# A change to a kernel

A Trainium2 kernel in raw Bass. Each change is traced through the code before it is run; then its result is given, and at the end why.

## The inputs

From the reference program:

~~~python
kernel_name = 'mk_adj_preln_d2_adj_r2_5b7474'
_drawn_inputs = setup_inputs
def setup_inputs(seed: int=0):
    np.random.seed(seed)
    _w = jnp.asarray
    def _rec_inputs():
        import jax
        import jax.numpy as jnp
        _gk = jax.random.key(seed)
        x = -0.000929 + 1 * jax.random.normal(jax.random.fold_in(_gk, 1), (4096, 128), jnp.float32)
        _w = (1.0 + jnp.arange(4096, dtype=jnp.float32)) ** (-0.5)
        _w = _w / _w.mean()
        _pij = jnp.clip(0.000976562 * _w[:, None] * _w[None, :], 0.0, 1.0)
        _a = jax.random.uniform(jax.random.fold_in(_gk, 2), (4096, 4096)) < _pij
        adj = _a.astype(jnp.int32)
        return (x, adj)
    x, adj = _rec_inputs()
    def _L0_gnn_setup():
        import jax, jax.numpy as jnp
        import numpy as np
        NEG_INF = -9000000000000000.0
        ALPHA = 0.2
        key = jax.random.key(seed)
        k1, k2, k3, k4 = jax.random.split(key, 4)
        N, F_IN, H, D = (4096, 128, 4, 32)
        h = jax.random.normal(k1, (N, F_IN), dtype=jnp.float32)
        adj = jax.random.randint(k2, (N, N), 0, 2, dtype=jnp.int32)
        W = jax.random.normal(k3, (F_IN, H * D), dtype=jnp.float32) * (1.0 / np.sqrt(F_IN))
        a = jax.random.normal(k4, (1, H, 2 * D), dtype=jnp.float32)
        return {'h': h, 'adj': adj, 'W': W, 'a': a}
    _L0_gnn_all = _L0_gnn_setup()
    _L0_gnn_in = {k: v for k, v in _L0_gnn_all.items() if k in ('W', 'a')}
    del _L0_gnn_all
    def _L1_gnn_setup():
        import jax, jax.numpy as jnp
        import numpy as np
        from jax import lax
        N = 4096
        D = 128
        CHUNK = 128
        key = jax.random.key(seed)
        k1, k2 = jax.random.split(key)
        x = jax.random.normal(k1, (N, D), dtype=jnp.float32)
        adj = jax.random.randint(k2, (N, N), 0, 2, dtype=jnp.int32)
        return {'x': x, 'adj': adj}
    _L1_gnn_all = _L1_gnn_setup()
    _L1_gnn_in = {k: v for k, v in _L1_gnn_all.items() if k in ()}
    del _L1_gnn_all
    return {'x': x, 'adj': adj, 'L0_gnn_W': _L0_gnn_in['W'], 'L0_gnn_a': _L0_gnn_in['a']}
def setup_inputs(seed=0):
    import zlib
    import numpy as np
    out = dict(_drawn_inputs(seed))
    spreads = {}
    factors = {}
    for name, (base, spread) in spreads.items():
        noise = np.random.default_rng([zlib.crc32(name.encode()), seed]).standard_normal(out[name].shape)
        drawn = base * np.exp(spread * noise) if base else spread * noise
        out[name] = jnp.asarray(drawn.astype(out[name].dtype))
    for name, factor in factors.items():
        out[name] = (out[name] * factor).astype(out[name].dtype)
    return out
~~~

## The kernel

This version passes the check below. Parts that the changes do not touch are left out, as marked.

~~~python
from contextlib import ExitStack
import concourse.bass as bass
from concourse import mybir
F32 = mybir.dt.float32
I32 = mybir.dt.int32
I16 = mybir.dt.int16
BF16 = mybir.dt.bfloat16
F16 = mybir.dt.float16
ALU = mybir.AluOpType
ACT = mybir.ActivationFunctionType
AX = mybir.AxisListType.X
P = 128
# ... lines 13 to 16 left out
    def __init__(self, eng, sem, base=0):
        self.eng, self.sem, self.base, self.n = eng, sem, base, 0
    def step(self, ins):
        self.n += 1
        ins.then_inc(self.sem, 1)
        self.eng.wait_ge(self.sem, self.base + self.n)
def general_path(nc, x, adj, W, a, out):
    N, D = x.shape
    H = a.shape[1]
    HD = a.shape[2] // 2
    T = N // P
    TG = 4
    NGRP = T // TG
    WX = D + 2 * H
    x_v = x.rearrange("(t p) d -> p t d", p=P)
    out_v = out.rearrange("(t p) d -> p t d", p=P)
    with ExitStack() as top:
        def sb(name, shape, dt=F32):
            return top.enter_context(nc.sbuf_tensor(name, shape, dt))
        ps = top.enter_context(nc.psum_tensor("ps", [P, 8, 512], F32))
        ident = sb("ident", [P, P])
        wx = sb("wx", [P, WX])
# ... lines 39 to 41 left out
        xs = sb("xs", [P, T, D])
        hn = sb("hn", [P, T, D])
        hT = sb("hT", [P, N])
        whx = sb("whx", [P, T, WX])
# ... lines 46 to 59 left out
                def sem(name):
                    return ctx.enter_context(nc.semaphore(f"{tag}_{name}"))
# ... lines 62 to 163 left out
                def sem(name):
                    return ctx.enter_context(nc.semaphore(f"g0_{name}"))
# ... lines 166 to 242 left out
        def dense_max():
            with ExitStack() as ctx:
                def sem(name):
                    return ctx.enter_context(nc.semaphore(f"g1_{name}"))
                NB = 4
# ... lines 248 to 277 left out
                def _(pe):
                    pe.wait_ge(copied, N + NB)
                    for t in range(T):
                        if t >= 4:
                            pe.wait_ge(summed, t - 3)
                        nc.tensor.transpose(ps[:, t % 4, 0:P], outT[:, t * P:(t + 1) * P], ident[:, :]).then_inc(tr_done, 1)
# ... lines 284 to 287 left out
def edge_batches(tiles):
# ... lines 289 to 298 stand in the diff
BITS = 8
# ... lines 300 to 302 left out
        self.batches = edge_batches(tiles)
        self.units = [u for b in self.batches for u in b]
        self.n, self.nb = len(self.units), len(self.batches)
        self.unit0, self.size, self.at, self.block0, self.free_after = [], [], [], [], []
        self.off = []
        self.unit_block0 = []
        n = un = 0
        for k, batch in enumerate(self.batches):
# ... lines 311 to 329 left out
        for k, batch in enumerate(self.batches):
# ... lines 331 to 336 left out
        self.last = [max(i for i in range(self.n) if self.units[i][0] == t) for t in range(tiles)]
        self.batch_of_unit = [k for k, b in enumerate(self.batches) for _ in b]
    def steps(self, k):
        u = self.batches[min(k, self.nb - 1)][0]
        return u[4] - 1 if flat(u) else 0
    def wide(self, k):
        return self.batches[min(k, self.nb - 1)][0][3] + 7 + self.steps(k)
    def whole(self, k):
        return [] if k == 0 or not 0 <= k < self.nb else [0, 1] if k == 1 else [k]
    def tiles(self, k):
        return sorted({u[0] for j in self.whole(k) for u in self.batches[j]})
def edge_path(nc, x, adj, W, a, out, top, missed):
    N, D = x.shape
    H = a.shape[1]
    HD = a.shape[2] // 2
    T = N // P
    WX = D + 2 * H
    C = N // BITS
    plan = Plan(T)
# ... lines 356 to 374 stand in the diff
    kq = sb("kq", [P, NB])
    last_q = sb("last_q", [P, NB])
    keep = sb("keep", [P, NB])
    def edge_attention():
      with ExitStack() as ctx:
        def sbl(name, shape, dt=F32):
            return ctx.enter_context(nc.sbuf_tensor(name, shape, dt))
        def sem(name):
            return ctx.enter_context(nc.semaphore(name))
        U = max(len(b) for b in plan.batches)
        XW = max(len(b) * plan.wide(k) for k, b in enumerate(plan.batches))
        SK = max(sum(u[5] for u in b) * b[0][3] for b in plan.batches)
        UK = max(len(b) * b[0][3] for b in plan.batches)
        SIZE = max(plan.size)
        adjt = sbl("adjf", [P, NA, N // 2], I32)
        adjb = sbl("adjb", [P, 2, N], BF16)
# ... lines 391 to 397 stand in the diff
        hTb = OQ[:, 0:8, :]
        whx = OQ[:, 24:24 + -(-T * WX // P), :].rearrange("p a b -> p (a b)")[:, 0:T * WX].rearrange("p (t w) -> p t w", w=WX)
        tri = sbl("tri", [P, P])
# ... lines 401 to 404 left out
        maskk = sbl("maskk", [P, BITS], I32)
# ... lines 406 to 426 stand in the diff
        em = sbl("em", [P, UK, H])
# ... lines 428 to 434 left out
        none = sbl("none", [P, T])
        ag = sbl("ag", [P, U, D + H])
# ... lines 437 to 452 stand in the diff
        adj_in = [sem(f"adj_in{b}") for b in range(NA)]
        adj_bf, packed, words_used = sem("adj_bf"), sem("packed"), sem("words_used")
        consts, pchain, chain = sem("consts"), sem("pchain"), sem("chain")
        packw_ready, wx_ready = sem("packw_ready"), sem("wx_ready")
        var0_ready, rstd0_ready, c0_ready = sem("var0_ready"), sem("rstd0_ready"), sem("c0_ready")
        tr0_done, hT_ready, mm0_done, whx_ready = sem("tr0_done"), sem("hT_ready"), sem("mm0_done"), sem("whx_ready")
# ... lines 459 to 470 stand in the diff
        oq_n = [0]
        for k in range(NBT):
            oq_n.append(oq_n[-1] + -(-plan.size[k] // 8))
        gat_need, tot = [], [0, 0]
# ... lines 475 to 492 stand in the diff
            if k < 0:
                return plan.last[0] + 1
            tiles = sum(TAKE[:k]) + (TAKE[k] * (j + 1) // POINTS if k < len(TAKE) else 0)
            return plan.last[min(tiles, T - 1)] + 1
        def words_free(k, j):
            n = taken(k, j)
            return min(max([t for t in range(T) if plan.last[t] < n], default=-1) + 2, T - 1)
# ... lines 500 to 517 left out
        def _(pool):
# ... lines 519 to 522 left out
            nc.gpsimd.memset(half[:, :], -0.5).then_inc(consts, 1)
            for k in range(BITS):
                nc.gpsimd.memset(maskk[:, k:k + 1], (1 << (9 + k)) + C - 1).then_inc(consts, 1)
            nc.gpsimd.iota(cnum[:, :], pattern=[[1, C]], base=0, channel_multiplier=0,
                           allow_small_or_imprecise_dtypes=True).then_inc(consts, 1)
# ... lines 528 to 535 stand in the diff
                           allow_small_or_imprecise_dtypes=True).then_inc(consts, 1)
            nc.gpsimd.memset(avg[:, :], 1.0 / N).then_inc(consts, 1)
            ch.step(nc.gpsimd.memset(tri[:, :], 1.0))
            nc.gpsimd.affine_select(out=tri[:, :], in_=tri[:, :], compare_op=ALU.is_gt, fill=0.0,
                                    base=0, pattern=[[1, P]], channel_multiplier=-1).then_inc(consts, 1)
            pool.wait_ge(consts, NCONST)
            for c in range(4):
# ... lines 543 to 547 left out
                nc.gpsimd.tensor_tensor(rstd[:, g], veps[:, g], half[:, g], ALU.pow).then_inc(rstd0_ready, 1)
            for g in range(1, T // 4):
                pool.wait_ge(whx_ready, 4 * g + 4)
# ... lines 551 to 565 stand in the diff
                        pool.wait_ge(agg_done, plan.tiles(plan.free_after[k])[-1] + 1)
# ... lines 567 to 578 left out
        def _(act):
# ... lines 580 to 587 left out
            def wh_out(g):
# ... lines 589 to 591 left out
                for k in range(4):
                    t = 4 * g + k
                    w = ps[:, 2 + 2 * (g % 2) + k // 2, (k % 2) * WX:(k % 2 + 1) * WX]
# ... lines 595 to 601 stand in the diff
                    if g >= 2:
# ... lines 603 to 608 left out
                    wh_out(g - 1)
# ... lines 610 to 616 stand in the diff
                while converted < min(last, T - 1):
                    converted += 1
                    convert(converted)
# ... lines 620 to 640 stand in the diff
                for j in plan.whole(k - 2):
                    act.wait_ge(d_ready, j + 1)
                    bl = slice(plan.at[j], plan.at[j] + plan.size[j])
                    nc.scalar.activation(G[:, bl, D:D + H], dq[:, bl, :], ACT.Exp).then_inc(p_ready, 1)
# ... lines 645 to 651 left out
                if k == 1:
                    act.wait_ge(wh_stored, 16 * (T // 4))
                    act.wait_ge(mean_done, 1)
                    nc.scalar.copy(mwh[:, 0:D], ps[:, 7, 0:D]).then_inc(mean_ready, 1)
# ... lines 656 to 671 stand in the diff
                pe.wait_ge(adj_bf, 2 * t + 2)
# ... lines 673 to 709 left out
            pe.wait_ge(whx_ready, T)
            packs = 0
            def pack_to(last):
                nonlocal packs
# ... lines 714 to 726 stand in the diff
                    nblk = 0
                    for j in plan.whole(k - 2):
                        for u, unit in enumerate(plan.batches[j]):
                            for b in range(unit[5]):
                                last = nc.tensor.matmul(ps[:, 4, nblk * 12:nblk * 12 + 12], Rm[:, plan.at[j] + plan.off[j][u] + b, :],
                                                        m3[:, (k + 1) % 2, u if k > 3 else 0, :, :].rearrange("p a h -> p (a h)"),
                                                        start=True, stop=True)
# ... lines 734 to 748 stand in the diff
                        if n >= 2:
                            pe.wait_ge(oq_ready, n - 1)
# ... lines 751 to 758 left out
                if 0 <= k - 1 < NBT:
# ... lines 760 to 762 left out
                    pe.wait_ge(oq_ready, oq_n[j + 1])
                    for u, unit in enumerate(plan.batches[j]):
                        for b in range(unit[5]):
                            o = plan.off[j][u] + b
# ... lines 767 to 774 stand in the diff
                              for u, unit in enumerate(plan.batches[j]) if unit[0] == t for b in range(unit[5])]
# ... lines 776 to 778 left out
                    if t == 0:
# ... lines 780 to 786 stand in the diff
            step = ch.step
            V = nc.vector
            def mark(ins):
                ch.n += 1
                ins.then_inc(chain, 1)
                return ch.n
            def need(n):
                dve.wait_ge(chain, n)
            def apart(ins):
                n = mark(ins)
                yield
                need(n)
# ... lines 799 to 802 left out
            def spread(ap, n, k):
                return ap.rearrange("p (b o) -> p b o", o=1).broadcast_to([P, n, k])
# ... lines 805 to 830 left out
            dve.wait_ge(consts, NCONST)
            words_at = {}
            def take_words(k, j):
                for v in range(0 if k < 0 else taken(k, j - 1), taken(k, j)):
                    t, r, F, _, GR, _ = plan.units[v]
# ... lines 836 to 843 stand in the diff
            def extract(k):
                batch = plan.batches[k]
                nu, K, GR = len(batch), batch[0][3], batch[0][4]
                wdk = wd[:, plan.word_at[plan.unit0[k]]:][:, 0:nu * 8 * GR].rearrange("p (u w) -> p u w", u=nu)
# ... lines 848 to 853 stand in the diff
                            n = mark(V.max(wsel[:, u * K + 8 * q:u * K + 8 * q + 8], wdk[:, u, :]))
# ... lines 855 to 869 left out
                yield from apart(V.tensor_tensor(cnd.rearrange("p (k b) -> p k b", b=BITS), spread(wi[:, 0:nu * K], nu * K, BITS),
                                     maskk[:, :].rearrange("p (o k) -> p o k", o=1).broadcast_to([P, nu * K, BITS]), ALU.bitwise_and))
# ... lines 872 to 878 stand in the diff
                        n = mark(V.max(Xk[:, u, 8 * q:8 * q + 8], cnd[:, c0:c1]))
# ... lines 880 to 891 left out
                mark(V.tensor_copy(Xk[:, :, K + 2], rown[:, :].broadcast_to([P, nu])))
# ... lines 893 to 969 stand in the diff
                    ub = slice(plan.block0[k] + plan.off[k][u], plan.block0[k] + plan.off[k][u] + unit[5])
# ... lines 971 to 973 left out
                eqk = eq[:, k % 2, 0:S * K].rearrange("p (b k) -> p b k", b=S)
# ... lines 975 to 1002 stand in the diff
# ... lines 1003 to 1005 left out
                eqk = eq[:, k % 2, 0:S * K].rearrange("p (b k o) -> p b k o", b=S, o=1).broadcast_to([P, S, K, H])
# ... lines 1007 to 1034 left out
            def less_max(k):
                dve.wait_ge(mback_done, k)
                n0 = 0
                for j in plan.whole(k):
# ... lines 1039 to 1043 left out
                    V.tensor_scalar(dq[:, at, :], dq[:, at, :], 0.0, None, ALU.min).then_inc(d_ready, 1)
                    n0 += S
            def weigh(k):
# ... lines 1047 to 1054 stand in the diff
                        last = V.tensor_tensor(g, g, G[:, bl, D:D + H].rearrange("p b (h o) -> p b h o", o=1).broadcast_to(
                            [P, unit[5], H, HD]), ALU.mult)
                        if k > 1 or (j == 1 and u == len(plan.batches[1]) - 1):
                            last.then_inc(g_ready, 1)
# ... lines 1059 to 1072 left out
            def finish_rest(k):
# ... lines 1074 to 1088 left out
                V.tensor_scalar(veps[:, g], agg[:, g, 1], EPS, None, ALU.add).then_inc(var1_ready, 1)
# ... lines 1090 to 1095 stand in the diff
                together(*when(new, extract, k), *when(plan.tiles(k - 4), finish_rest, k - 4))
# ... lines 1097 to 1110 left out
    def edge_max():
      with ExitStack() as ctx:
        def sbl(name, shape, dt=F32):
            return ctx.enter_context(nc.sbuf_tensor(name, shape, dt))
        def sem(name):
            return ctx.enter_context(nc.semaphore(name))
# ... lines 1117 to 1123 left out
        S = sbl("S", [P, 5, P])
# ... lines 1125 to 1195 left out
        def _(dve):
# ... lines 1197 to 1202 left out
            for n in range(NB + 7):
# ... lines 1204 to 1218 left out
                if m in LASTB:
# ... lines 1220 to 1223 left out
                    if F > 1:
                        if r == 0:
                            last = V.tensor_copy(pl[:, 0, :], o)
                        else:
                            last = V.tensor_tensor(pl[:, 0, :], pl[:, 0, :], o, ALU.max)
# ... lines 1229 to 1272 left out
~~~

## The check

Each version is built for the chip and then run in the instruction-level simulator with its race detector on. The run must end, and the outputs must be finite and agree with the reference within bounds. A version can fail by a data race, a semaphore race, a deadlock, NaN or inf, wrong values, a read of memory that it has not written, or a refusal by the build. The simulator fills memory that was never written with NaN and refuses most reads of bytes that still belong to an earlier tile.

## Change 1, to the kernel above

~~~diff
--- before.py
+++ after.py
@@ -289,10 +289,9 @@
     blocks = {1: 11, 2: 8, 3: 7, 4: 6, 5: 6}
     def unit(t):
         b = blocks.get(t, 5 if t < 10 else 4 if t < 18 else 3)
-        K, GR = (24, 8) if t < 4 else (32, 4) if t < 6 else (24, 3) if t < 12 else (16, 2)
-        return (t, 0, 1, K, GR, b)
+        return (t, 0, 1, 24 if t < 4 else 16, 8 if t < 4 else 4 if t < 11 else 2, b)
     hubs = [(0, r, 8, 32, 4, 3) for r in range(8)]
-    cuts = [1, 2, 4, 6, 9, 12, 17, 23, 29, tiles]
+    cuts = [1, 2, 4, 7, 11, 16, 22, 28, tiles]
     return [hubs[0:4], hubs[4:8]] + [[unit(t) for t in range(a, b)] for a, b in zip(cuts, cuts[1:])]
 def flat(unit):
     return unit[2] == 1 and unit[3] == 8 * unit[4]
@@ -356,19 +355,22 @@
     RING = plan.ring
     NV, NB, NBT = plan.n, plan.blocks, plan.nb
     MAXB = max(g[5] for g in plan.units)
+    ROWS = (1 << 8 + BITS) + C
     NA = 4
-    wh_table = nc.dram_tensor("wh_table", [N, WX], F32).ap()
-    h1_table = nc.dram_tensor("h1_table", [N, D], F32).ap()
+    wh_table = nc.dram_tensor("wh_table", [ROWS, WX], F32).ap()
+    h1_table = nc.dram_tensor("h1_table", [ROWS, D], F32).ap()
     x_v = x.rearrange("(t p) d -> p t d", p=P)
-    wh_v = wh_table.rearrange("(t p) d -> p t d", p=P)
-    h1_v = h1_table.rearrange("(t p) d -> p t d", p=P)
+    def in_table(table, t0, t1):
+        row = (1 << 9 + t0 * P // C) + t0 * P % C
+        return table[row:row + (t1 - t0) * P, :].rearrange("(t p) d -> p t d", p=P)
     out_v = out.rearrange("(t p) d -> p t d", p=P)
     def sb(name, shape, dt=F32):
         return top.enter_context(nc.sbuf_tensor(name, shape, dt))
     ps = top.enter_context(nc.psum_tensor("psf", [P, 8, 512], F32))
     ident = sb("identf", [P, P])
     identb = sb("identb", [P, P], BF16)
-    iota = sb("iota", [P, MAXB * P], I16)
+    iota = sb("iota", [P, P], I16)
+    zero = sb("zero", [1, WX])
     xs = sb("xsf", [P, T, D])
     idx = sb("idx", [P, NB], I32)
     meta = sb("meta", [P, NB, 3])
@@ -391,7 +393,8 @@
         Rm = sbl("Rm", [P, RING, P], BF16)
         OQ = sbl("OQ", [P, RING, P])
         G = sbl("G", [P, RING, WX])
-        near = sbl("near", [P, 2, MAXB * P], I16)
+        near = sbl("near", [P, 2, MAXB * P], F16)
+        iota2 = sbl("iota2", [P, MAXB * P], I16)
         slots = sbl("slots", [P, 32], I16)
         hn = G[:, 0:T, 0:D]
         whsum = G[:, 40:44, 0:D]
@@ -406,21 +409,20 @@
         qpos = sbl("qpos", [P, MAXB])
         rown = sbl("rown", [P, 1])
         X = sbl("X", [P, 2, XW])
-        Xr = sbl("Xr", [P, XW])
-        Xb = sbl("Xb", [P, 3, XW], BF16)
-        s_all = sbl("s_all", [P, T, H])
+        Xb = sbl("Xb", [P, 2, XW], BF16)
+        s3 = sbl("s3", [P, 3, T, H], BF16)
+        s3b = sbl("s3b", [P, U, H], BF16)
         wd = sbl("wd", [P, plan.word_room])
         wi = sbl("wi", [P, UK], I32)
         cand = sbl("cand", [P, UK * BITS], I32)
         valid = sbl("valid", [P, 3, UK])
-        some = sbl("some", [P, U])
+        mid = sbl("mid", [P, U])
+        half_n = sbl("half_n", [P, U])
         part = sbl("part", [P, max(len(b) * b[0][4] for b in plan.batches)])
-        place = sbl("place", [P, max(plan.size[k] * plan.steps(k) for k in range(plan.nb))])
+        place = sbl("place", [P, max(plan.size[k] * max(1, plan.steps(k)) for k in range(plan.nb))])
         slot_q = sbl("slot_q", [P, SIZE])
-        ends = sbl("ends", [P, 2, U])
         eq = sbl("eq", [P, 2, SK], BF16)
         sq = sbl("sq", [P, RING, H])
-        jq = sbl("jq", [P, 5, SIZE])
         e = sbl("e", [P, RING, H])
         dq = sbl("dq", [P, RING, H])
         E2 = sbl("E2", [P, SK * H])
@@ -437,16 +439,16 @@
         den = sbl("den", [P, U, H])
         hp = sbl("hp_f", [P, U, D])
         ex = sbl("ex", [P, U, D])
+        dnone = sbl("dnone", [P, 2, P])
         h1b = sbl("h1b", [P, 2, U, D])
         mwh = sbl("mwh", [P, D + H])
-        dnone = sbl("dnone", [P, 2, P])
         stats = sbl("stats", [P, T, 6])
         agg = sbl("agg", [P, T, 2])
         veps = sbl("veps", [P, T])
         rstd = sbl("rstd", [P, T])
         half = sbl("half", [P, T])
         bias = sbl("bias", [P, T])
-        wx = OQ[:, 12:14, :].rearrange("p a b -> p (a b)")[:, 0:WX]
+        wx = OQ[:, 60:62, :].rearrange("p a b -> p (a b)")[:, 0:WX]
         abc = OQ[:, 8:10, :].rearrange("p a b -> p (a b)")
         wa = OQ[:, 10:12, :].rearrange("p a b -> p (a b)").rearrange("p (h s d) -> p h s d", h=H, s=2)
         w_in, x_in = sem("w_in"), [sem(f"x_in{c}") for c in range(4)]
@@ -459,12 +461,13 @@
         wh_stored, ident_ready, summed, c0_pool = sem("wh_stored"), sem("ident_ready"), sem("summed"), sem("c0_pool")
         mean_done, mean_ready, s_copied = sem("mean_done"), sem("mean_ready"), sem("s_copied")
         x_ready, off_done, r_ready, xb_ready = sem("x_ready"), sem("off_done"), sem("r_ready"), sem("xb_ready")
-        sel_done, oqt_done, oq_ready, idx_ready = sem("sel_done"), sem("oqt_done"), sem("oq_ready"), sem("idx_ready")
+        mid_ready, near_ready, zeroed = sem("mid_ready"), sem("near_ready"), sem("zeroed")
+        none_ready, dnone_ready = sem("none_ready"), sem("dnone_ready")
+        sel_read, sel_done, oqt_done, oq_ready, idx_ready = sem("sel_read"), sem("sel_done"), sem("oqt_done"), sem("oq_ready"), sem("idx_ready")
         gathered = [sem(f"gathered{b}") for b in range(2)]
         e2_ready, rowe_done, max_ready, mback_done = sem("e2_ready"), sem("rowe_done"), sem("max_ready"), sem("mback_done")
         d_ready, p_ready, g_ready, agg_done = sem("d_ready"), sem("p_ready"), sem("g_ready"), sem("agg_done")
-        none_ready, dnone_ready = sem("none_ready"), sem("dnone_ready")
-        ag_ready, g_pool = sem("ag_ready"), sem("g_pool")
+        ag_ready = sem("ag_ready")
         hp_ready, ex_ready, var1_ready, rstd1_ready = sem("hp_ready"), sem("ex_ready"), sem("var1_ready"), sem("rstd1_ready")
         h1_ready, h1_stored = sem("h1_ready"), [sem(f"h1_stored{b}") for b in range(2)]
         block = ctx.enter_context(nc.Block("edges0"))
@@ -475,18 +478,18 @@
         for k in range(NBT):
             tot[k % 2] += 16 * plan.size[k]
             gat_need.append(tot[k % 2])
+        def chunks(f):
+            tl = plan.tiles(f)
+            cuts = sorted({tl[0], tl[-1] + 1} | {t for t in tl if t % 4 == 0})
+            return list(zip(cuts, cuts[1:]))
+        h1_sent, sent = {}, [16, 0]
+        for f in range(NBT):
+            if plan.tiles(f):
+                sent[f % 2] += 16 * len(chunks(f))
+                h1_sent[f] = sent[f % 2]
         POINTS = 4
         POOL_LN = T // 8 - 1
-        NCONST = 1 + BITS + 7 + 1
-        def pool_tiles(k):
-            tl = plan.tiles(k)
-            return tl[:len(tl) // 2] if len(tl) > 2 else []
-        weighed_at, weighed_by = {}, [0, 0]
-        for k in range(NBT):
-            for t in plan.tiles(k):
-                by = int(t in pool_tiles(k))
-                weighed_by[by] += 1
-                weighed_at[t] = ([g_ready, g_pool][by], weighed_by[by])
+        NCONST = 1 + BITS + 8 + 1
         TAKE = [2, 2, 3, 3, 3, 4, 5, 5]
         TAKE += [T - 1 - sum(TAKE)]
         def taken(k, j):
@@ -528,8 +531,11 @@
             nc.gpsimd.memset(ones_b[:, :], 1.0).then_inc(consts, 1)
             nc.gpsimd.iota(qpos[:, :], pattern=[[P, MAXB]], base=0, channel_multiplier=1,
                            allow_small_or_imprecise_dtypes=True).then_inc(consts, 1)
-            nc.gpsimd.iota(iota[:, :], pattern=[[1, MAXB * P]], base=1, channel_multiplier=0,
+            nc.gpsimd.iota(iota[:, :], pattern=[[1, P]], base=1, channel_multiplier=0,
                            allow_small_or_imprecise_dtypes=True).then_inc(consts, 1)
+            nc.gpsimd.iota(iota2[:, :], pattern=[[2, MAXB * P]], base=1, channel_multiplier=0,
+                           allow_small_or_imprecise_dtypes=True).then_inc(consts, 1)
+            nc.gpsimd.memset(zero[:, :], 0.0).then_inc(zeroed, 1)
             nc.gpsimd.iota(slots[:, :], pattern=[[1, 32]], base=0, channel_multiplier=0,
                            allow_small_or_imprecise_dtypes=True).then_inc(consts, 1)
             nc.gpsimd.iota(rown[:, :], pattern=[[0, 1]], base=1, channel_multiplier=1,
@@ -551,15 +557,8 @@
                 nc.gpsimd.tensor_tensor(whsum, whx[:, 0:4, 0:D] if g == 1 else whsum, whx[:, 4 * g:4 * g + 4, 0:D], ALU.add
                                         ).then_inc(summed, 1)
                 pool.wait_ge(summed, g)
-            pool.wait_ge(wh_stored, 16 * (T // 4))
+            pool.wait_ge(wh_stored, 16 * (T // 4) + 16)
             for k in range(NBT + 4):
-                for u, t in enumerate(pool_tiles(k - 2)):
-                    pool.wait_ge(p_ready, k - 1)
-                    at = plan.at[k - 2] + plan.off[k - 2][u]
-                    n = plan.batches[k - 2][u][5]
-                    g = G[:, at:at + n, 0:D].rearrange("p b (h d) -> p b h d", h=H)
-                    nc.gpsimd.tensor_tensor(g, g, G[:, at:at + n, D:D + H].rearrange("p b (h o) -> p b h o", o=1).broadcast_to(
-                        [P, n, H, HD]), ALU.mult).then_inc(g_pool, 1)
                 if k < NBT:
                     pool.wait_ge(idx_ready, k + 1)
                     if plan.free_after[k] >= 0:
@@ -595,7 +594,10 @@
                     nc.scalar.activation(whx[:, t, :], w, ACT.Copy, scale=rstd[:, t:t + 1]).then_inc(whx_ready, 1)
             def store_wh(g):
                 act.wait_ge(whx_ready, 4 * g + 4)
-                act.dma_start(wh_v[:, 4 * g:4 * g + 4, :], whx[:, 4 * g:4 * g + 4, :]).then_inc(wh_stored, 16)
+                act.dma_start(in_table(wh_table, 4 * g, 4 * g + 4), whx[:, 4 * g:4 * g + 4, :]).then_inc(wh_stored, 16)
+            act.wait_ge(zeroed, 1)
+            act.dma_start(wh_table[0:1, :], zero[:, :]).then_inc(wh_stored, 16)
+            act.dma_start(h1_table[0:1, :], zero[:, 0:D]).then_inc(h1_stored[0], 16)
             for g in range(T // 4 + 1):
                 if g < T // 4:
                     act.wait_ge(tr0_done, g + 1)
@@ -610,7 +612,6 @@
                 if g >= 2:
                     store_wh(g - 2)
             store_wh(T // 4 - 1)
-            nc.scalar.copy(s_all[:, :, :], whx[:, :, D + H:D + 2 * H]).then_inc(s_copied, 1)
             converted = 0
             def convert_to(last):
                 nonlocal converted
@@ -620,21 +621,18 @@
             convert_to(words_free(-1, POINTS - 1) + 2)
             for k in range(NBT + 4):
                 convert_to(words_free(k, 0) + 2)
-                f = k - 4
-                tl = plan.tiles(f)
-                if tl:
-                    act.wait_ge(rstd1_ready, f)
-                    if f >= 3:
-                        act.wait_ge(h1_stored[f % 2], 16 * ((f - 1) // 2))
-                    for j, t in enumerate(tl):
-                        nc.scalar.activation(h1b[:, f % 2, j, :], xs[:, t, :], ACT.Relu, bias=bias[:, t:t + 1],
-                                             scale=rstd[:, t:t + 1]).then_inc(h1_ready, 1)
-                    act.wait_ge(h1_ready, tl[-1] + 1)
-                    act.dma_start(h1_v[:, tl[0]:tl[-1] + 1, :], h1b[:, f % 2, 0:len(tl), :]).then_inc(h1_stored[f % 2], 16)
+                for u in range(len(plan.batches[k]) if k < NBT else 0):
+                    n, B = plan.unit0[k] + u, plan.batches[k][u][5]
+                    act.wait_ge(mid_ready, k + 1)
+                    if n >= 2:
+                        act.wait_ge(r_ready, n - 1)
+                    nc.scalar.activation(near[:, n % 2, 0:B * P], iota2[:, 0:B * P], ACT.Abs, bias=mid[:, u:u + 1], scale=0.5).then_inc(near_ready, 1)
                 if k < NBT:
                     for j in range(0, plan.size[k], 8):
                         nb = min(8, plan.size[k] - j)
                         act.wait_ge(oqt_done, oq_n[k] + j // 8 + 1)
+                        if k == 0 and j == 0:
+                            act.wait_ge(s_copied, 1)
                         nc.scalar.copy(OQ[:, plan.at[k] + j:plan.at[k] + j + nb, :],
                                        ps[:, 5 - 2 * ((oq_n[k] + j // 8) % 2), :].bitcast(BF16)[:, 0:nb * P].rearrange("p (b q) -> p b q", q=P)
                                        ).then_inc(oq_ready, 1)
@@ -656,16 +654,31 @@
                 for j, t in enumerate(plan.tiles(k - 2)):
                     if j == 0:
                         act.wait_ge(none_ready, k - 2)
-                    if t >= 2:
-                        act.wait_ge(agg_done, t - 1)
-                    nc.scalar.activation(dnone[:, t % 2, :], ident[:, :], ACT.Copy, scale=none[:, t:t + 1]).then_inc(dnone_ready, 1)
+                        for i in plan.tiles(k - 2)[:2]:
+                            if i >= 2:
+                                act.wait_ge(agg_done, i - 1)
+                            nc.scalar.activation(dnone[:, i % 2, :], ident[:, :], ACT.Copy, scale=none[:, i:i + 1]).then_inc(dnone_ready, 1)
                     act.wait_ge(agg_done, t + 1)
+                    if t + 2 in plan.tiles(k - 2):
+                        nc.scalar.activation(dnone[:, t % 2, :], ident[:, :], ACT.Copy, scale=none[:, t + 2:t + 3]).then_inc(dnone_ready, 1)
                     if k - 3 >= 1:
                         act.wait_ge(hp_ready, k - 3)
                     nc.scalar.copy(ag[:, j, :], ps[:, 6 + t % 2, 0:D + H]).then_inc(ag_ready, 1)
                 convert_to(words_free(k, 3) + 2)
-            for b in range(2):
-                act.wait_ge(h1_stored[b], 16 * len(range(2 - b, NBT, 2)))
+                f = k - 4
+                tl = plan.tiles(f)
+                if tl:
+                    act.wait_ge(rstd1_ready, f)
+                    if f >= 3:
+                        act.wait_ge(h1_stored[f % 2], h1_sent[f - 2])
+                    for j, t in enumerate(tl):
+                        nc.scalar.activation(h1b[:, f % 2, j, :], xs[:, t, :], ACT.Relu, bias=bias[:, t:t + 1],
+                                             scale=rstd[:, t:t + 1]).then_inc(h1_ready, 1)
+                    act.wait_ge(h1_ready, tl[-1] + 1)
+                    for c0, c1 in chunks(f):
+                        act.dma_start(in_table(h1_table, c0, c1), h1b[:, f % 2, c0 - tl[0]:c1 - tl[0], :]).then_inc(h1_stored[f % 2], 16)
+            for f in (NBT - 2, NBT - 1):
+                act.wait_ge(h1_stored[f % 2], h1_sent[f])
         @block.tensor
         def _(pe):
             def pack(t):
@@ -714,13 +727,16 @@
                 while packs < last:
                     packs += 1
                     pack(packs)
+            def offsets(k):
+                nu, K = len(plan.batches[k]), plan.batches[k][0][3]
+                pe.wait_ge(x_ready, k + 1)
+                if k:
+                    pe.wait_ge(sel_read, k)
+                Xk = X[:, k % 2, 0:nu * plan.wide(k)].rearrange("p (u w) -> p u w", u=nu)
+                nc.tensor.matmul(ps[:, 2, 512 - nu:512], tri[:, :], Xk[:, :, K + 1], start=True, stop=True).then_inc(off_done, 1)
+            offsets(0)
             for k in range(NBT + 2):
-                K, W_ = plan.batches[min(k, NBT - 1)][0][3], plan.wide(k)
-                if k < NBT:
-                    pe.wait_ge(x_ready, k + 1)
-                    nu = len(plan.batches[k])
-                    Xk = X[:, k % 2, 0:nu * plan.wide(k)].rearrange("p (u w) -> p u w", u=nu)
-                    nc.tensor.matmul(ps[:, 2, 512 - nu:512], tri[:, :], Xk[:, :, K + 1], start=True, stop=True).then_inc(off_done, 1)
+                W_ = plan.wide(k)
                 pack_to(words_free(k, 0))
                 if plan.whole(k - 2):
                     pe.wait_ge(max_ready, k - 2)
@@ -734,15 +750,16 @@
                                 nblk += 1
                     last.then_inc(mback_done, 1)
                 if k < NBT:
-                    pe.wait_ge(r_ready, k + 1)
+                    pe.wait_ge(r_ready, plan.unit0[k] + len(plan.batches[k]))
                     pe.wait_ge(xb_ready, k + 1)
                     for u, unit in enumerate(plan.batches[k]):
                         for b in range(unit[5]):
                             o = plan.off[k][u] + b
-                            for part in range(3):
-                                last = nc.tensor.matmul(ps[:, 2, o * W_:(o + 1) * W_], Rm[:, plan.at[k] + o, :],
-                                                        Xb[:, part, u * W_:(u + 1) * W_],
-                                                        start=(part == 0), stop=(part == 2))
+                            for h in range(2):
+                                nc.tensor.matmul(ps[:, 2, o * W_:(o + 1) * W_], Rm[:, plan.at[k] + o, :],
+                                                 Xb[:, h, u * W_:(u + 1) * W_], start=(h == 0), stop=False)
+                            last = nc.tensor.matmul(ps[:, 2, (o + 1) * W_ - H:(o + 1) * W_], Rm[:, plan.at[k] + o, :],
+                                                    s3b[:, u, :], start=False, stop=True)
                     last.then_inc(sel_done, 1)
                     for j in range(0, plan.size[k], 8):
                         n = oq_n[k] + j // 8
@@ -767,8 +784,11 @@
                             last = nc.tensor.matmul(ps[:, 4, u * Kj * H:(u + 1) * Kj * H], OQ[:, plan.at[j] + o, :],
                                                     E2[:, o * Kj * H:(o + 1) * Kj * H], start=(b == 0), stop=(b == unit[5] - 1))
                     last.then_inc(rowe_done, 1)
+                pack_to(words_free(k, 3))
+                if k + 1 < NBT:
+                    offsets(k + 1)
                 for t in plan.tiles(k - 2):
-                    pe.wait_ge(*weighed_at[t])
+                    pe.wait_ge(g_ready, t + 1)
                     if t >= 2:
                         pe.wait_ge(ag_ready, t - 1)
                     blocks = [plan.at[j] + plan.off[j][u] + b for j in plan.whole(k - 2)
@@ -780,7 +800,6 @@
                         pe.wait_ge(mean_ready, 2)
                     pe.wait_ge(dnone_ready, t + 1)
                     nc.tensor.matmul(ps[:, 6 + t % 2, 0:D + H], dnone[:, t % 2, :], mwh[:, :], start=False, stop=True).then_inc(agg_done, 1)
-                pack_to(words_free(k, 3))
         @block.vector
         def _(dve):
             ch = Chain(dve, chain)
@@ -836,8 +855,9 @@
                     b = plan.batch_of_unit[v]
                     at = plan.word_at[v]
                     dve.wait_ge(packed, t + 1)
+                    words = ps[:, t % 2, :].rearrange("p (m g f) -> p f g m", g=GR, f=F)
                     for g in range(GR):
-                        last = V.max(wd[:, at + g * 8:at + g * 8 + 8], ps[:, t % 2, r + g * F:C:GR * F])
+                        last = V.max(wd[:, at + g * 8:at + g * 8 + 8], words[:, r, g, :])
                         if g < GR - 1:
                             words_at[b] = mark(last)
                     last.then_inc(words_used, 1)
@@ -848,6 +868,7 @@
                 dve.wait_ge(words_used, plan.unit0[k] + nu)
                 yield
                 need(words_at[k])
+                steps = plan.steps(k)
                 if 8 * GR > K:
                     for q in range(K // 8):
                         for u in range(nu):
@@ -872,7 +893,6 @@
                 if k >= 2:
                     dve.wait_ge(off_done, k - 1)
                 Xk = X[:, k % 2, 0:nu * plan.wide(k)].rearrange("p (u w) -> p u w", u=nu)
-                steps = plan.steps(k)
                 for q in range(K // 8):
                     for u in range(nu):
                         c0, c1 = (u * K * BITS, (u + 1) * K * BITS) if not steps else ((u * K + 8 * q) * BITS, (u * K + 8 * q + 8) * BITS)
@@ -893,77 +913,56 @@
                 if steps:
                     cg = part[:, 0:nu * GR].rearrange("p (u g) -> p u g", u=nu)
                     yield from apart(V.tensor_reduce(cg, vk.rearrange("p u (g m) -> p u g m", m=8), AX, ALU.add))
-                    for i in range(1, GR):
-                        if i == 1:
-                            m = mark(V.tensor_scalar(Xk[:, :, K + 7], cg[:, :, 0], -1.0, 8.0, ALU.mult, ALU.add))
-                        else:
-                            yield
-                            need(m)
-                            m = mark(V.scalar_tensor_tensor(out=Xk[:, :, K + 6 + i], in0=Xk[:, :, K + 5 + i], scalar=8.0,
-                                                            in1=cg[:, :, i - 1], op0=ALU.add, op1=ALU.subtract))
+                    mark(V.tensor_scalar(Xk[:, :, K + 3], cg[:, :, 0], -1.0, 8.0, ALU.mult, ALU.add))
                     V.tensor_reduce(Xk[:, :, K + 1], cg, AX, ALU.add).then_inc(x_ready, 1)
                 else:
                     V.tensor_reduce(Xk[:, :, K + 1], vk, AX, ALU.add).then_inc(x_ready, 1)
             def rows_of_edges(k):
                 batch = plan.batches[k]
                 nu, K = len(batch), batch[0][3]
-                W_ = nu * plan.wide(k)
-                Xk = X[:, k % 2, 0:W_].rearrange("p (u w) -> p u w", u=nu)
+                wide = plan.wide(k)
+                own = wide - H
+                Xk = X[:, k % 2, 0:nu * wide].rearrange("p (u w) -> p u w", u=nu)
+                Xh = [Xb[:, h, 0:nu * wide].rearrange("p (u w) -> p u w", u=nu) for h in range(2)]
                 t0 = batch[0][0]
-                s_k = s_all[:, t0:t0 + 1, :].broadcast_to([P, nu, H]) if batch[0][2] > 1 else s_all[:, t0:t0 + nu, :]
-                if k == 0:
-                    dve.wait_ge(s_copied, 1)
-                mark(V.tensor_copy(Xk[:, :, K + 3:K + 7], s_k))
+                if k:
+                    dve.wait_ge(sel_done, k)
+                for h in range(3):
+                    s_k = s3[:, h, t0:t0 + 1, :].broadcast_to([P, nu, H]) if batch[0][2] > 1 else s3[:, h, t0:t0 + nu, :]
+                    mark(V.tensor_copy(Xh[h][:, :, own:wide] if h < 2 else s3b[:, 0:nu, :], s_k))
                 dve.wait_ge(off_done, k + 1)
-                mark(V.tensor_copy(Xk[:, :, K], ps[:, 2, 512 - nu:512]))
-                n = mark(V.tensor_scalar(some[:, 0:nu], Xk[:, :, K + 1], 1.0, None, ALU.min))
-                mark(V.tensor_tensor(ends[:, 1, 0:nu], ps[:, 2, 512 - nu:512], Xk[:, :, K + 1], ALU.add))
+                off = ps[:, 2, 512 - nu:512]
+                if k:
+                    dve.wait_ge(near_ready, plan.unit0[k])
+                V.scalar_tensor_tensor(out=mid[:, 0:nu], in0=Xk[:, :, K + 1], scalar=-0.5, in1=off, op0=ALU.mult, op1=ALU.subtract
+                                       ).then_inc(mid_ready, 1)
+                n = mark(V.tensor_copy(Xk[:, :, K], off))
+                m = mark(V.tensor_scalar(half_n[:, 0:nu], Xk[:, :, K + 1], 0.5, None, ALU.mult))
+                if plan.free_after[k] >= 0:
+                    dve.wait_ge(agg_done, plan.tiles(plan.free_after[k])[-1] + 1)
                 yield
                 need(n)
-                mark(V.scalar_tensor_tensor(out=ends[:, 0, 0:nu], in0=ps[:, 2, 512 - nu:512], scalar=1.0, in1=some[:, 0:nu],
-                                            op0=ALU.add, op1=ALU.mult))
-                yield
-                need(n + 1)
-                yield from apart(V.tensor_tensor(ends[:, 1, 0:nu], ends[:, 1, 0:nu], some[:, 0:nu], ALU.mult))
-                if plan.free_after[k] >= 0:
-                    dve.wait_ge(agg_done, plan.tiles(plan.free_after[k])[-1] + 1)
-                if k:
-                    dve.wait_ge(sel_done, k)
-                Xf = X[:, k % 2, 0:W_]
-                yield from apart(V.tensor_copy(Xb[:, 0, 0:W_], Xf))
-                yield from apart(V.tensor_tensor(Xr[:, 0:W_], Xf, Xb[:, 0, 0:W_], ALU.subtract))
-                yield from apart(V.tensor_copy(Xb[:, 1, 0:W_], Xr[:, 0:W_]))
-                V.tensor_tensor(Xb[:, 2, 0:W_], Xr[:, 0:W_], Xb[:, 1, 0:W_], ALU.subtract).then_inc(xb_ready, 1)
-                made, used = {}, {}
-                for p0 in range(0, nu, 2):
-                    pair = range(p0, min(p0 + 2, nu))
-                    for u in pair:
-                        B = batch[u][5]
-                        if p0:
-                            yield
-                            need(used[u - 2])
-                        made[u] = mark(V.tensor_scalar(near[:, u % 2, 0:B * P], iota[:, 0:B * P], ends[:, 0, u:u + 1], ends[:, 1, u:u + 1],
-                                                        ALU.max, ALU.min))
-                    for u in pair:
-                        B = batch[u][5]
-                        at = plan.at[k] + plan.off[k][u]
-                        yield
-                        need(made[u])
-                        ins = V.tensor_tensor(Rm[:, at:at + B, :].rearrange("p b q -> p (b q)"), near[:, u % 2, 0:B * P],
-                                              iota[:, 0:B * P], ALU.is_equal)
-                        if u < nu - 1:
-                            used[u] = mark(ins)
-                ins.then_inc(r_ready, 1)
+                yield from apart(V.tensor_copy(Xh[0][:, :, 0:own], Xk[:, :, 0:own]))
+                V.tensor_tensor(Xh[1][:, :, 0:own], Xk[:, :, 0:own], Xh[0][:, :, 0:own], ALU.subtract).then_inc(xb_ready, 1)
+                need(m)
+                for u in range(nu):
+                    B = batch[u][5]
+                    n = plan.unit0[k] + u
+                    at = plan.at[k] + plan.off[k][u]
+                    yield
+                    dve.wait_ge(near_ready, n + 1)
+                    V.tensor_scalar(Rm[:, at:at + B, :].rearrange("p b q -> p (b q)"), near[:, n % 2, 0:B * P], half_n[:, u:u + 1], None,
+                                    ALU.is_lt).then_inc(r_ready, 1)
             def edges(k):
                 batch = plan.batches[k]
                 nu, K, S = len(batch), batch[0][3], plan.size[k]
                 bl = slice(plan.block0[k], plan.block0[k] + S)
                 at = slice(plan.at[k], plan.at[k] + S)
                 dve.wait_ge(sel_done, k + 1)
-                sel = ps[:, 2, 0:S * plan.wide(k)].rearrange("p (b w) -> p b w", b=S)
+                wide, steps = plan.wide(k), plan.steps(k)
+                sel = ps[:, 2, 0:S * wide].rearrange("p (b w) -> p b w", b=S)
                 n = mark(V.tensor_copy(meta[:, bl, :], sel[:, :, K:K + 3]))
-                mark(V.tensor_copy(sq[:, at, :], sel[:, :, K + 3:K + 7]))
-                steps = plan.steps(k)
+                mark(V.tensor_copy(sq[:, at, :], sel[:, :, wide - H:wide]))
                 yield
                 need(n)
                 for u, unit in enumerate(batch):
@@ -975,28 +974,17 @@
                 pr = prod[:, 0:S * K].rearrange("p (b k) -> p b k", b=S)
                 slot = kq[:, bl]
                 if steps:
-                    pos = place[:, 0:S * steps].rearrange("p (b i) -> p b i", b=S)
-                    yield from apart(V.tensor_tensor(pos, sel[:, :, K + 7:K + 7 + steps], spread(kq[:, bl], S, steps), ALU.add))
-                    for i in range(steps):
-                        n = mark(V.scalar_tensor_tensor(out=pos[:, :, i], in0=pos[:, :, i], scalar=8.0 * (i + 1), in1=pos[:, :, i],
-                                                        op0=ALU.is_ge, op1=ALU.mult))
-                    yield
-                    need(n)
-                    for i in range(steps):
-                        yield from apart(V.tensor_tensor(slot_q[:, 0:S], slot, pos[:, :, i], ALU.max))
-                        slot = slot_q[:, 0:S]
+                    yield from apart(V.tensor_tensor(place[:, 0:S], sel[:, :, K + 3], kq[:, bl], ALU.add))
+                    yield from apart(V.scalar_tensor_tensor(out=place[:, 0:S], in0=place[:, 0:S], scalar=8.0, in1=place[:, 0:S],
+                                                            op0=ALU.is_ge, op1=ALU.mult))
+                    slot = slot_q[:, 0:S]
+                    yield from apart(V.tensor_tensor(slot, kq[:, bl], place[:, 0:S], ALU.max))
                 yield from apart(V.tensor_tensor(eqk, slots[:, 0:K].rearrange("p (o k) -> p o k", o=1).broadcast_to([P, S, K]),
                                      spread(slot, S, K), ALU.is_equal))
-                yield from apart(V.tensor_tensor(pr, eqk, sel[:, :, 0:K], ALU.mult))
-                yield from apart(V.tensor_reduce(jq[:, 0, 0:S], pr, AX, ALU.add))
-                n = mark(V.tensor_copy(jq[:, 1, 0:S].bitcast(I32), jq[:, 0, 0:S]))
-                m = mark(V.tensor_scalar(jq[:, 2, 0:S].bitcast(I32), jq[:, 0, 0:S].bitcast(I32), 23, None, ALU.logical_shift_right))
+                V.tensor_tensor(pr, eqk, sel[:, :, 0:K], ALU.mult).then_inc(sel_read, 1)
                 yield
-                need(n)
-                yield from apart(V.tensor_scalar(jq[:, 3, 0:S].bitcast(I32), jq[:, 1, 0:S].bitcast(I32), C - 1, None, ALU.bitwise_and))
-                yield from apart(V.scalar_tensor_tensor(out=jq[:, 4, 0:S], in0=jq[:, 2, 0:S].bitcast(I32), scalar=float(C),
-                                            in1=jq[:, 3, 0:S].bitcast(I32), op0=ALU.mult, op1=ALU.add))
-                V.tensor_scalar(idx[:, bl], jq[:, 4, 0:S], -float((127 + 9) * C), 0.0, ALU.add, ALU.max).then_inc(idx_ready, 1)
+                dve.wait_ge(sel_read, k + 1)
+                V.tensor_reduce(idx[:, bl], pr, AX, ALU.max).then_inc(idx_ready, 1)
             def scores(k):
                 K, S = plan.batches[k][0][3], plan.size[k]
                 at = slice(plan.at[k], plan.at[k] + S)
@@ -1047,8 +1035,6 @@
                 for j in plan.whole(k):
                     dve.wait_ge(p_ready, j + 1)
                     for u, unit in enumerate(plan.batches[j]):
-                        if unit[0] in pool_tiles(j):
-                            continue
                         at = plan.at[j] + plan.off[j][u]
                         bl = slice(at, at + unit[5])
                         g = G[:, bl, 0:D].rearrange("p b (h d) -> p b h d", h=H)
@@ -1090,6 +1076,13 @@
                 V.tensor_scalar(bias[:, g], agg[:, g, 0], -1.0, None, ALU.mult).then_inc(var1_ready, 1)
             def when(there, stage, k):
                 return [stage(k)] if there else []
+            dve.wait_ge(whx_ready, T)
+            s_all = whx[:, :, D + H:D + 2 * H]
+            E3 = E2[:, 0:T * H].rearrange("p (t h) -> p t h", h=H)
+            step(V.tensor_copy(s3[:, 0, :, :], s_all))
+            step(V.tensor_tensor(E3, s_all, s3[:, 0, :, :], ALU.subtract))
+            step(V.tensor_copy(s3[:, 1, :, :], E3))
+            V.tensor_tensor(s3[:, 2, :, :], E3, s3[:, 1, :, :], ALU.subtract).then_inc(s_copied, 1)
             take_words(-1, POINTS - 1)
             for k in range(NBT + 4):
                 new = k < NBT
~~~

### Trace

1. Hunks in order.
 - `edge_batches`: K and GR per tile, and `cuts`, which now give 8 batches of whole tiles after 2 hub batches.
 - `ROWS`, larger `wh_table`/`h1_table`, `in_table`; `iota` shrinks; new `zero`.
 - `near` becomes F16, new `iota2`. `Xb` has 2 parts. New `s3`, `s3b`, `mid`, `half_n`. `Xr`, `s_all`, `some`, `ends`, `jq` go. `wx` moves to OQ 60:62.
 - Semaphores `mid_ready`, `near_ready`, `zeroed`, `sel_read` come; `g_pool` goes. `chunks` and `h1_sent` are new; `NCONST` rises by 1.
 - Pool: two more constants written, no weighing, `wh_stored` wait raised by 16.
 - ACT: two zero-row DMAs, `near` by Abs, `dnone` two tiles ahead, h1 output at the end of the trip.
 - PE: `offsets(k+1)` one trip early in bank 2, selection in 2+1 parts, `pack_to(words_free(k, 3))` earlier.
 - DVE: strided word view, one step column, new `rows_of_edges`, index by max, `s3` setup.

2. Plan. The batches after the hubs are [1], [2,3], [4..6], [7..10], [11..15], [16..21], [22..27], [28..31]. Each has one K and GR. Sizes are 12, 12, 11, 15, 17, 19, 20, 20, 18, 12. Does bank 2 hold selection and offsets? Hubs: 12*39 = 468, offsets from 508. Batch 3: 15*31 = 465. Batch 7: 20*24 = 480, offsets from 506. All fit in 512. `flat` holds only for K=16, GR=2, so steps is 0 or 1. The one step column K+3 suffices, and `own = wide - H` is K+3 or K+4. Closed.

3. Table rows. C = 512, so ROWS = 65536 + 512 = 66048. `in_table(…, 0, 4)` starts at 512; tiles 28..31 start at 1<<16 = 65536 and end at 66048. A candidate is `(1 << (9+k)) + c`, the same row. `chunks` cuts at multiples of 4, so a run never crosses a bit's region; tiles 7..10 give (7,8),(8,11). Unselected positions give 0, the zero row. Are two bf16 parts exact? At 65536+c the bf16 step is 512 and the residue is at most 256 in size, which bf16 holds; smaller bits scale down. Offsets below 1408 need 11 bits. Scores keep three parts through `s3b`. Values hold. The gather call itself and any bound in it are left out.

4. Rm. `iota2` is 2i+1, so Abs yields |i + 0.5 - off - n/2|, and `is_lt half_n` is true exactly for off <= i < off+n. F16 rounds only above 1024, while half_n stays at 16 or less. For n = 0 nothing is below 0. `iota2` reaches 2815, within I16. ACT reads `mid` after `mid_ready`, and DVE rewrites it after `near_ready >= unit0[k]`. Slot n%2 of `near` waits for `r_ready >= n-1`. Closed.

5. Constants. `NCONST` 17 to 18 matches the added `iota2` increment; `zero` uses `zeroed`. `s3[:, 2]` is written with `.then_inc(s_copied, 1)` and DVE itself no longer waits for `s_copied`. Is the read in `rows_of_edges(0)` stale? `extract(0)` lies between, with `apart` waits on later DVE instructions. VectorE is a strict FIFO queue per the Trainium skill's TensorE page, and the unchanged `weigh` signals only its last hub multiply for several, so a later completion stands for the earlier ones. ACT overwrites OQ (and perhaps whx) only after `s_copied`. Closed.

6. PSUM accumulation. For each o, h=0 starts, h=1 adds, and the third matmul adds on the last H columns. All bits there were set by h=0, so per the skill's PSUM page it accumulates. `offsets(k+1)` writes bank 2 after `sel_read >= k+1`, which the last read of `sel` increments; DVE reads the offsets before `xb_ready` lets selection write. No bank conflict.

7. Deadlock? PE trip k now waits for `x_ready >= k+2` before aggregating batch k-2. `extract(k+1)` begins the next DVE trip with `finish_rest(k-3)`, which needs earlier aggregates. The words it needs are taken by the end of trip k: cumulative TAKE is 2, 4, 7, 10, 13, 17, 22, 27, 31 against batches 1..9, whose last tiles are 0, 1, 3, 6, 10, 15, 21, 27, 31. The earlier `pack_to(words_free(k, 3))` needs conversions: between point 2 and point 3 the tiles grow by at most 2 (TAKE 5: 3 to 5), equal to the +2 lead if ACT converts for point 2 before its `agg_done` wait, on lines left out. No cycle is visible. `dnone` slot t%2 is rewritten only after `agg_done >= t+1`, and the first two tiles are made before that wait. Closed.

8. h1 semaphores. `sent = [16, 0]` counts the zero DMA on `h1_stored[0]`. Batch 1 sends 16 on parity 1; batch 2 brings parity 0 to 32. At f=4 the wait is for 32, everything issued on that semaphore so far. Every later wait is likewise for the full count. Closed.

9. `wh_stored`. Increments: `act.dma_start(wh_table[0:1, :], zero[:, :]).then_inc(wh_stored, 16)` plus eight `store_wh` DMAs, 9*16 = 144. Pool was raised: `pool.wait_ge(wh_stored, 16 * (T // 4) + 16)` is 144. ACT's other wait stands unaltered: `if k == 1: act.wait_ge(wh_stored, 16 * (T // 4))`, which is 128. Before the change 128 was the whole total; now it is short by one DMA. Which eight DMAs meet it? The zero row and seven stores could, or eight stores without the zero row, or a mix of partial counts. The nine DMAs are issued with no wait between them on completions. The skill's DMA page says completion is not FIFO per issuing engine and warns of DMAs in flight sharing a semaphore, so the identity is not fixed.

10. Does another order make the wait harmless? Pool passes 144 before gather 0. If ACT at k=1 already depends on data from gather 0, all nine have landed. The printed ACT actions ahead of it in trip 1 are `near` (on `mid_ready >= 2`), OQ copies (on `oqt_done`) and `whole(-1)`, which is empty. PE transposes batch 1 before its `rowe` for batch 0. None of these needs gather 0 in printed code. The DVE order of `scores(0)` against `rows_of_edges(1)`, and ACT's lines just before the wait, are left out.

11. Is data harmed? `whx` occupies OQ from 24, while batches 0 and 1 have 24 blocks. If `plan.at` follows in order, batch 2 overwrites it in trip 2, likely after gather 0 through scores. So actual corruption is improbable; the defect is the wait itself.

12. Space and operands. In SBUF, `Xr`, `jq`, `s_all` and a third of `Xb` go, against about 2.8 KiB for `iota2` and small tiles. Pool's new writes and ACT's Abs are on SBUF. An int32 output from a max reduction holds integers below 2^17, exact in fp32. `plan.ring` is left out, so OQ 60:62 cannot be checked.

13. Weighing. The arithmetic, tables and PSUM use close. The one disagreement found is the count of 128 left against nine DMAs totalling 144, met at ACT's trip 1. It is a semaphore race unless an unseen dependency on gather 0 precedes it. Behind it rank the unseen gather bound and conversion points. The forecast is a semaphore race, with a substantial chance that hidden ordering lets the version pass.

Verdict before the run: it fails with a semaphore race (chance of passing: 46 in 100).

### Result

The version failed with a semaphore race.

~~~text
SemaphoreRace: Activation (I-929) waits for semaphore $124 wh_stored >= 128, which can be met by Activation (I-775) (incremented it to 16), Activation (I-800) (incremented it to 32), Activation (I-811) (incremented it to 48), Activation (I-821) (incremented it to 64), Activation (I-832) (incremented it to 80), Activation (I-842) (incremented it to 96), Activation (I-853) (incremented it to 112), Activation (I-860) (incremented it to 128) and also by Activation (I-800) (incremented it to 32), Activation (I-811) (incremented it to 48), Activation (I-821) (incremented it to 64), Activation (I-832) (incremented it to 80), Activation (I-842) (incremented it to 96), Activation (I-853) (incremented it to 112), Activation (I-860) (incremented it to 128), Activation (I-862) (incremented it to 144): on hardware the wait may pass after either.
~~~

## Trying a fix

Step 9 of the trace found this fault: Activation (I-929) is the k == 1 wait for wh_stored >= 128, and I-775 is the zero-row DMA, the ninth increment that lifts the total to 144. The repair makes ACT wait for all nine, as Pool's wait already does.

~~~diff
--- before.py
+++ after.py
@@ -649,5 +649,5 @@
                 convert_to(words_free(k, 2) + 2)
                 if k == 1:
-                    act.wait_ge(wh_stored, 16 * (T // 4))
+                    act.wait_ge(wh_stored, 16 * (T // 4) + 16)
                     act.wait_ge(mean_done, 1)
                     nc.scalar.copy(mwh[:, 0:D], ps[:, 7, 0:D]).then_inc(mean_ready, 1)
~~~

With 144 required, the wait is for every increment that wh_stored ever gets, so only one set of DMAs meets it, and Pool already waits for the same total. No count, space or order elsewhere moves, and all nine DMAs are issued before the trips, so no deadlock comes from it. The h1_stored waits ask for full counts. The remaining risk is a second fault behind the first, in left-out lines such as the gather bound or the conversion points. Chance of passing: 77 in 100.

The patched version passed the check.

The run confirms the cure: both waits on `wh_stored` now ask for the full 144. It orders ACT after the zero row too, which the shared semaphore requires, and gives up no part of the change; it was not run on a chip. The cause calls I-775 "the ninth increment that lifts the total to 144": it is the added ninth DMA, but the message has it increment to 16 and I-862 to 144.

## Why change 1 failed

The rule follows from the message and agrees with the DMA page of the Trainium skill: for DMA increments of 16 each, as here, one that a wait does not count is safe only when it is ordered after the wait or after the increments counted. DMAs in flight from one engine are ordered in neither way. Before the change ACT's wait asked for the whole total, with no uncounted increment.

On a chip the wait could really pass early. Whether data would suffer is unclear: the wait likely guards the reuse of `whx`'s bytes in `OQ`, and gather 0, behind Pool's 144, may order that reuse through lines left out (not run).

The trace in hindsight. Step 9 decided it. The result settles step 10's doubt: no ordering in the left-out lines made the wait unambiguous for the checker. The patched version's pass shows that no second fault stood behind it in the check, neither at the gather bound nor in the conversion points that step 13 ranked next.

Step 12's balance is false: "`Xr`, `jq`, `s_all` and a third of `Xb` go, against about 2.8 KiB". Those free 624 + 512 + 400 + 312 = 1,848 bytes per partition, less than `iota2`'s 2,816; the balance also omits `iota`'s shrinkage of 2,560 and the growth of `RING`. Its "about 2.8 KiB for `iota2` and small tiles" is low as well: `iota2` alone takes that, and `s3` and `zero` add 768 + 544 bytes. Step 5 calls `weigh` unchanged, but its hunk drops the `pool_tiles` skip; only the `g_ready` signal that the step cites stands in unchanged lines. Step 11's `plan.at` rested on left-out lines, and the run does not show its value.

To carry over. When a change adds a DMA to a semaphore that others already use, find every wait on that semaphore, on every engine, and check that each increment it does not count is ordered after the wait or after the increments it counts; for DMAs in flight together, that means that the wait must count them all. Here one waiter was raised and another was left at the old total.
